# A change to a kernel

A Trainium2 kernel in raw Bass. Each change is traced through the code before it is run; then its result is given, and at the end why.

## The inputs

The reference program's inputs, by name, type and shape:

~~~text
x: float32 [1250, 512]
src: int32 [20000]
dst: int32 [20000]
edge_weight: float32 [20000]
node_vec1: float32 [1250, 1]
L0_gnn_W: float32 [512, 512]
L1_gnn_f_w1: float32 [64, 16]
L1_gnn_f_b1: float32 [16]
L1_gnn_f_w2: float32 [16, 16]
L1_gnn_f_b2: float32 [16]
L1_gnn_s1_w: float32 [4, 16, 512]
L1_gnn_s1_b: float32 [4, 512]
L1_gnn_b1_w: float32 [4, 16, 512]
L1_gnn_b1_b: float32 [4, 512]
L1_gnn_wq: float32 [4, 512, 512]
L1_gnn_bq: float32 [4, 512]
L1_gnn_wk: float32 [4, 512, 512]
L1_gnn_bk: float32 [4, 512]
L1_gnn_wv: float32 [4, 512, 512]
L1_gnn_bv: float32 [4, 512]
L1_gnn_wo: float32 [4, 512, 512]
L1_gnn_bo: float32 [4, 512]
L1_gnn_s2_w: float32 [4, 16, 512]
L1_gnn_s2_b: float32 [4, 512]
L1_gnn_b2_w: float32 [4, 16, 512]
L1_gnn_b2_b: float32 [4, 512]
L1_gnn_m_w1: float32 [4, 512, 512]
L1_gnn_m_b1: float32 [4, 512]
L1_gnn_m_w2: float32 [4, 512, 512]
L1_gnn_m_b2: float32 [4, 512]
L2_gnn_eps: float32 [1]
L2_gnn_W1: float32 [512, 512]
L2_gnn_b1: float32 [512]
L2_gnn_gamma1: float32 [512]
L2_gnn_beta1: float32 [512]
L2_gnn_W2: float32 [512, 512]
L2_gnn_b2: float32 [512]
L2_gnn_gamma2: float32 [512]
L2_gnn_beta2: float32 [512]
L3_gnn_Ws: float32 [8, 512, 64]
L3_gnn_Wb: float32 [8, 64]
L3_gnn_a_w: float32 [8, 128]
L3_gnn_a_b: float32 [8]
~~~

## The kernel

This version passes the check below. Parts that the changes do not touch are left out, as marked.

~~~python
from contextlib import ExitStack
import numpy as np
import concourse.bass as bass
from concourse import mybir
ALU = mybir.AluOpType
ACT = mybir.ActivationFunctionType
AX = mybir.AxisListType
F32 = mybir.dt.float32
F32R = mybir.dt.float32r
BF16 = mybir.dt.bfloat16
F16 = mybir.dt.float16
I32 = mybir.dt.int32
NODES, DIM, EDGES = 1250, 512, 20000
TILE = 125
TILES = NODES // TILE
ETILES = EDGES // TILE
SETS = 5
BAND = 32
BANDS = -(-NODES // BAND)
# ... lines 20 to 22 left out
CHUNKS = DIM // 128
BANK = 512
CUTS = [(0, 512), (512, 1024), (1024, NODES)]
MASKED = -1.0e30
EPS = 1e-5
LAYERS1, HEADS1, HDIM1 = 4, 4, 128
# ... lines 29 to 32 left out
def packer(nc, start):
    at = [start]
    def place(name, shape, dtype):
        size = int(np.prod(shape[1:])) * (2 if dtype in (BF16, F16) else 4)
        t = nc.alloc_sbuf_tensor_at(name, shape, dtype, offset=SBUF_BASE + at[0])
        at[0] += -(-size // 32) * 32
        return t
    return place
def edge_bands(nc, fx, psum, src, dst, weight, count_rows, x):
    with ExitStack() as ctx:
        def sem(name):
            return ctx.enter_context(nc.semaphore(name))
        place = packer(nc, WORK1)
# ... lines 46 to 48 left out
        cols = place("edge_columns", [128, 3, ETILES], F32)
        parts = place("weight_parts", [128, ETILES, 3], BF16)
# ... lines 51 to 95 left out
        def _(sp):
# ... lines 97 to 109 left out
        def _(pool):
# ... lines 111 to 120 left out
        def _(dve):
# ... lines 122 to 156 left out
            low = psum[0:BANDS, 3 * BANK:3 * BANK + ETILES]
            high = psum[0:BANDS, 4 * BANK:4 * BANK + ETILES]
# ... lines 159 to 217 left out
        def _(pe):
            pe.wait_ge(consts, 7)
            pe.wait_ge(floats, 6)
            for a in range(3):
                pe.transpose(psum[0:TILE, a * BANK:a * BANK + 128], rows_f[:, a, 0, :], ident[:, :]).then_inc(turned, 1)
# ... lines 223 to 273 left out
        def _(act):
# ... lines 275 to 293 left out
PLANE = CHUNKS * NODES * 4
LOGS_AT = 0
TURNED_AT = LOGS_AT + TILES * WIDE * 4
SLOT_A_AT = TURNED_AT + 2 * PLANE
SLOT_B_AT = SLOT_A_AT + PLANE
VALUES_AT = SLOT_B_AT + 4 * 5024
WORK_AT = VALUES_AT + TILES * DIM * 4
# ... lines 301 to 304 left out
LAST_AT = WORK_AT + TILES * DIM * 4 + 640
ROW_TAIL = 2 * CHUNKS * DIM * 4
PI = float(np.pi)
SPLIT_ROWS, LOW_ROWS = 48, 32
# ... lines 309 to 312 left out
        place = packer(nc, WORK_AT + TILES * DIM * 4)
        self.bias_a = place("score_bias_row", [128, HEADS3], F32)
        place = packer(nc, LAST_AT)
# ... lines 316 to 324 left out
        place = packer(nc, FIXED_AT)
# ... lines 326 to 337 left out
        self.qkb = place("head_biases", [128, 3, LAYERS1 * HEADS1], F32)
# ... lines 339 to 343 left out
        self.before = packer(nc, HEADW_AT)("layer_input", [128, TILES, DIM], F32)
# ... lines 345 to 347 left out
def wait_apart(eng, fx, sem, value):
    eng.wait_ge(sem, value)
    eng.sem_inc(fx.passed, 1)
# ... lines 351 to 354 left out
def norm_std(nc, fx, at, std_ready):
    nc.scalar.activation(fx.std[0:TILE, at:at + 1], fx.moments[0:TILE, at, 1:2], ACT.Sqrt,
                         bias=fx.eps[0:TILE, :]).then_inc(std_ready, 1)
# ... lines 358 to 367 left out
def first_layer(nc, fx, psum, log_rows, w0, noise, f_w1, f_b1, f_w2, f_b2, bq, bk, b1):
    with ExitStack() as ctx:
        def sem(name):
            return ctx.enter_context(nc.semaphore(name))
        place = packer(nc, TURNED_AT + TILES * WIDE * 4)
        sum_t = place("edge_sums_turned", [128, CHUNKS, NODES], F32)
        w_sb = place("first_weight", [128, CHUNKS, DIM], F32)
        place = packer(nc, VALUES_AT)
# ... lines 376 to 380 left out
        place = packer(nc, HEADW_AT)
# ... lines 382 to 409 left out
        def _(sp):
# ... lines 411 to 426 left out
        def _(pool):
# ... lines 428 to 433 left out
        def _(dve):
# ... lines 435 to 477 left out
        def _(act):
# ... lines 479 to 481 left out
            nc.scalar.activation(inner[:, :], psum[0:COND, 3 * BANK:3 * BANK + NODES], ACT.Silu,
                                 bias=fb1[:, :]).then_inc(inner_ready, 1)
            act.wait_ge(cond_prod, 1)
            nc.scalar.activation(plain[:, :], psum[0:96, 3 * BANK:3 * BANK + NODES], ACT.Identity, bias=fb2[:, :]).then_inc(cond_ready, 1)
            for t in range(TILES):
                if t >= 2:
                    act.wait_ge(log_ready, t - 1)
                nc.scalar.activation(logs[0:TILE, t % 2, :], fx.count_src[0:TILE, t, 0:NODES], ACT.Ln,
                                     bias=fx.tiny[0:TILE, :]).then_inc(log_plain, 1)
# ... lines 491 to 498 left out
        def _(pe):
# ... lines 500 to 523 left out
            for t in range(TILES):
                if t >= 2:
                    pe.wait_ge(added, t - 1)
                for c in range(CHUNKS):
                    mm = pe.matmul(psum[0:TILE, (6 + t % 2) * BANK:(7 + t % 2) * BANK],
                                   sum_t[:, c, t * TILE:(t + 1) * TILE], w_sb[:, c, :], start=(c == 0), stop=(c == CHUNKS - 1))
                mm.then_inc(prod, 1)
def three(pe, out, left, right, first, last):
    (lh, ll), (rh, rl) = left, right
    pe.matmul(out, lh, rh, start=first, stop=False, skip_group_check=True)
    pe.matmul(out, lh, rl, start=False, stop=False, skip_group_check=True)
    return pe.matmul(out, ll, rh, start=False, stop=last, skip_group_check=True)
def second_layer(nc, fx, psum, spill, count_rows, wq, wk, wv, wo, m1, m2, bv, bo, b2, s1, sb1, t1, tb1, s2, sb2, t2, tb2):
    with ExitStack() as ctx:
# ... lines 538 to 540 left out
        place = packer(nc, TURNED_AT)
        y_h = place("turned_high", [128, CHUNKS, NODES], F32R)
        y_l = place("turned_low", [128, CHUNKS, NODES], F32R)
# ... lines 544 to 555 stand in the diff
        hidden = packer(nc, VALUES_AT)("hidden_rows", [128, 2, CHUNKS, 250], F32)
        place = packer(nc, WORK_AT + TILES * DIM * 4)
        xn = place("normed_rows", [128, 2, DIM], F32)
        yr = place("conditioned_rows", [128, 2, DIM], F32)
        vf = place("value_rows", [128, 2, DIM], F32)
# ... lines 561 to 567 stand in the diff
        sw = place("condition_weight_parts", [96, 2, DIM], F32R)
        raw = place("condition_weights", [32, 2, DIM], F32)
        stage = place("weight_stage", [128, 2, DIM], F32)
        pair_y = (y_h, y_l)
# ... lines 572 to 579 left out
        w_ready = sem("w_ready")
# ... lines 581 to 595 left out
        y_low = sem("y_low")
# ... lines 597 to 601 left out
        proj_prod = sem("proj_prod")
        proj_high = sem("proj_high")
        proj_low = sem("proj_low")
# ... lines 605 to 609 left out
        parts_clear = sem("probability_parts_clear")
# ... lines 611 to 626 left out
        x_done = sem("x_done")
        x2_biased = sem("x2_biased")
# ... lines 629 to 637 stand in the diff
        PROJECT_AT = {AFTER + TILES: (0,), AFTER + TILES + 1: (1,), AFTER + TILES + 2: (2,), AFTER + TILES + 3: (3, 4, 5)}
        SPILLS = ((0, 4), (4, 8), (8, TILES))
        def bank(n):
            return psum[:, n * BANK:(n + 1) * BANK]
        def cols(t):
            return slice(t * TILE, (t + 1) * TILE)
# ... lines 644 to 649 left out
        def steps_of(bp, more):
            return range(0 if bp >= 0 else AFTER, AFTER + TILES + (more if bp < LAYERS1 - 1 else 0))
        def kept_rows(t):
            return early[0:TILE, t, :] if t < EARLY else fx.nodes[0:TILE, t, :]
        def score_bank(h, i):
            return 3 * ((h + i) % 2)
# ... lines 656 to 662 stand in the diff
            return rows.rearrange("p (d n) -> p d n", n=TILE)
        def row_scores(dve, scores, i, T, scale):
# ... lines 665 to 669 left out
        def row_mass(dve, i, T):
            m = fx.mass[0:TILE, i]
            dve.wait_ge(exped, T + 1)
            dve.tensor_scalar(m[:, 1:2], m[:, 0:1], 1e-30, None, ALU.max).then_inc(inverted, 1)
            dve.wait_ge(inverted, 2 * T + 1)
            dve.reciprocal(m[:, 2:3], m[:, 1:2]).then_inc(inverted, 1)
        block = ctx.enter_context(nc.Block())
        @block.sync
        def _(sp):
            def weight(b, i, src):
                sp.wait_ge(w_ready, 24 * b + i + 1)
                sp.dma_start(stage[:, i % 2, :] if len(src.shape) == 2 else
                             stage[:, i % 2, :].rearrange("p (c n) -> p c n", c=CHUNKS), src).then_inc(stage_loaded[i % 2], 16)
            def rows_of(w, b, c):
                return w[b:b + 1, c * 128:(c + 1) * 128, :].rearrange("a p n -> (a p) n")
            def head_of(w, b, h):
                return w[b:b + 1, :, h * HDIM1:(h + 1) * HDIM1].rearrange("a (c p) n -> p (a c) n", p=128)
            def condition(b, mats, ph):
                if b > 0 or ph == 1:
                    sp.wait_ge(conds_ready, 2 * b + ph)
                for k, (w, bias) in enumerate(mats):
                    sp.dma_start(raw[0:COND, k, :], w[b:b + 1].rearrange("a c n -> (a c) n")).then_inc(raw_loaded, 16)
                    sp.dma_start(raw[COND:COND + 1, k, :], bias[b:b + 1, :]).then_inc(raw_loaded, 16)
            def bias_row(out, v, b, n):
                if n > 0:
                    sp.wait_ge(bias_loaded, 16 * n)
                sp.dma_start(out[:, :], v[b:b + 1, :].broadcast_to([128, DIM])).then_inc(bias_loaded, 16)
            def block_inputs(b):
                condition(b, ((s1, sb1), (t1, tb1)), 0)
                for i in (0, 1):
                    weight(b, i, rows_of(wv, b, i))
                if b > 0:
                    sp.wait_ge(x2_biased, 10 * b)
                bias_row(row_a, bv, b, 3 * b)
# ... lines 704 to 710 stand in the diff
                        sp.dma_start(spill[b].rearrange("(t p) d -> p t d", p=TILE)[a:z, t0:t1_], fx.nodes[a:z, t0:t1_]).then_inc(x_spilled, 16)
            sp.wait_ge(w_ready, 2)
# ... lines 713 to 715 left out
            for b in range(LAYERS1):
                kept = spill[b].rearrange("(t p) d -> p t d", p=TILE)
                for h in range(HEADS1):
                    for i in range(TILES):
# ... lines 720 to 723 left out
                        sp.dma_start_transpose(pt[:, T % 2, 0:TILES], parts[:, T % 2, 0:TILES].rearrange("p d n -> p (d n)")).then_inc(high_turned[T % 2], 16)
                        sp.wait_ge(part_low, T + 1)
# ... lines 726 to 732 stand in the diff
                            condition(b, ((s2, sb2), (t2, tb2)), 1)
                        if h == HEADS1 - 1 and i == 3:
                            sp.wait_ge(proj_prod, 24 * b + 24)
# ... lines 736 to 740 left out
                for i in (2, 3):
                    weight(b, 12 + i, rows_of(wo, b, i))
                sp.wait_ge(o_done, 40 * b + 40)
                for k, t in enumerate(range(EARLY, TILES, 2)):
# ... lines 745 to 765 left out
        def _(pool):
            def split(b, i, high, low):
                st = stage[:, i % 2, :]
                wait_apart(pool, fx, stage_loaded[i % 2], 16 * (12 * b + i // 2 + 1))
                if len(high.shape) == 3:
                    st = st.rearrange("p (c n) -> p c n", c=CHUNKS)
                nc.gpsimd.tensor_copy(high, st).then_inc(split_high, 1)
                pool.wait_ge(split_high, 24 * b + i + 1)
                nc.gpsimd.tensor_tensor(low, st, high.bitcast(F32), ALU.subtract).then_inc(w_ready, 1)
            def condition(b, ph):
# ... lines 776 to 781 left out
                nc.gpsimd.tensor_tensor(sw[32:64], raw[:, :, :], sw[0:32].bitcast(F32), ALU.subtract).then_inc(conds_ready, 1)
# ... lines 783 to 785 left out
            for k in range(2):
                pool.memset(raw[:, k, :], 0.0).then_inc(w_ready, 1)
            pool.wait_ge(w_ready, 2)
            def between(bp):
                b = bp
                if b >= 0:
                    for i in range(12, 16):
                        pool.wait_ge(split_high, 24 * b + i + 1)
                        nc.gpsimd.tensor_tensor(wb[1][:, i - 12, :], stage[:, i % 2, :], wb[0][:, i - 12, :].bitcast(F32),
                                                ALU.subtract).then_inc(w_ready, 1)
# ... lines 796 to 819 left out
                    for i in range(4):
                        split(b, 20 + i, wb[0][:, i, :], wb[1][:, i, :])
# ... lines 822 to 824 left out
                if b < LAYERS1:
# ... lines 826 to 830 left out
                    for i in range(4):
                        split(b, i, wa[0][:, i, :], wa[1][:, i, :])
# ... lines 833 to 839 stand in the diff
                            pool.wait_ge(v_copied, 10 * b + i + 1)
                            nc.gpsimd.tensor_tensor(vf[0:TILE, i % 2, :], vf[0:TILE, i % 2, :], row_a[0:TILE, :],
                                                    ALU.add).then_inc(v_sum, 1)
                        if i >= 1:
                            t = i - 1
                            pool.wait_ge(v_high, 10 * b + t + 1)
                            nc.gpsimd.tensor_tensor(v_l[0:TILE, t, :], vf[0:TILE, t % 2, :], v_h[0:TILE, t, :],
                                                    ALU.subtract).then_inc(v_low, 1)
# ... lines 848 to 867 stand in the diff
            def modulation(b, ph, t):
                L = 20 * b + 10 * ph + t
# ... lines 870 to 872 left out
                for k in range(2):
                    mm = pe.matmul(bank(k)[0:TILE], fx.cond[:, cols(t)], sw[:, k, :], start=True, stop=True)
                mm.then_inc(mod_ready, 1)
            def turn_rows(b, ph, t):
                L = 20 * b + 10 * ph + t
                pe.wait_ge(y_ready, L + 1)
                if L >= 2:
                    pe.wait_ge(y_low, L - 1)
                for c in range(CHUNKS):
                    mm = pe.transpose(bank(4 * (t % 2) + 2)[:, c * TILE:(c + 1) * TILE], yr[0:TILE, t % 2, c * 128:(c + 1) * 128],
                                      fx.ident[0:TILE, 0:TILE])
                mm.then_inc(y_turned, 1)
            def rows_product(t, n, weights, split=None, attended=None):
                for c in range(CHUNKS):
                    if split is not None:
                        pe.wait_ge(w_ready, split + c + 1)
                    if attended is not None:
                        pe.wait_ge(att_low, attended + c + 1 + (t if c == CHUNKS - 1 else 0))
# ... lines 891 to 893 left out
            def hidden_half(b, k):
                n, half = k // 2, k % 2
                if k == 0:
                    pe.wait_ge(w_ready, 24 * b + 20 + 2)
                if half == 0:
                    pe.wait_ge(y_low, 20 * b + 10 + 2 * n + 2)
# ... lines 900 to 911 left out
            def second_rows(b, t):
                pe.wait_ge(h_low, 5 * b + t // 2 + 1)
                if t == 0:
                    pe.wait_ge(w_ready, 24 * b + 24 + 2)
                pe.wait_ge(*((residual, 10 * b + 9 + t) if t < 2 else (x_done, 10 * b + 10 + t - 1)))
                rows_product(t, 4 * (t % 2) + 3, wb).then_inc(m_prod, 1)
            def value_rows(b, t):
                pe.wait_ge(y_low, 20 * b + t + 1)
                if t >= 2:
                    pe.wait_ge(v_copied, 10 * b + t - 1)
# ... lines 922 to 948 stand in the diff
                        output_rows(bp, s)
                    if bp >= 0 and s >= AFTER and s - AFTER < TILES:
# ... lines 951 to 955 left out
                    if bp >= 0:
                        for k in HIDDEN_AT.get(s, ()):
                            hidden_half(bp, k)
# ... lines 959 to 965 stand in the diff
                    T = 40 * b + 10 * h + i
                    if i == 0 and h > 0:
                        pe.wait_ge(scored, T)
                        pe.wait_ge(proj_low, 24 * b + 6 * h + 5)
                    elif i >= 2:
# ... lines 971 to 980 stand in the diff
                    pe.wait_ge(high_turned[T % 2], 16 * (T // 2 + 1))
                    pe.wait_ge(low_turned[T % 2], 16 * (T // 2 + 1))
                    if h == HEADS1 - 1 and i > 0:
                        pe.wait_ge(o_done, T - 1)
                        pe.wait_ge(proj_low, 24 * b + 24)
                    elif T >= 1:
                        pe.wait_ge(o_done, T)
                    for d in range(TILES):
                        mm = three(pe, bank(weighted_bank(h, i))[:, 0:TILE], [p[0:TILE, d, h * HDIM1:(h + 1) * HDIM1] for p in (v_h, v_l)],
                                   [pt[0:TILE, T % 2, k * TILES + d, 0:TILE] for k in range(2)], d == 0, d == TILES - 1)
                    mm.then_inc(pv_done, 1)
                pe.wait_ge(proj_low, 24 * b + 6)
                pe.wait_ge(v_copied, 10 * b + 10)
# ... lines 994 to 1013 stand in the diff
        @block.scalar
        def _(act):
            def turned_high(b, ph, t):
                act.wait_ge(y_turned, 20 * b + 10 * ph + t + 1)
                nc.scalar.activation(y_h[:, :, cols(t)], bank(4 * (t % 2) + 2)[:, 0:4 * TILE].rearrange("p (c n) -> p c n", c=4),
# ... lines 1019 to 1022 left out
            def normed(b, ph, t):
                act.wait_ge(shift_ready, 20 * b + 10 * ph + t + 1)
                nc.scalar.activation(xn[0:TILE, t % 2, :], fx.nodes[0:TILE, t, :], ACT.Identity,
                                     bias=fx.shift[0:TILE, t % 2:t % 2 + 1],
                                     scale=fx.rstd[0:TILE, t % 2:t % 2 + 1]).then_inc(xn_ready, 1)
            def condition_high(b):
                act.wait_ge(raw_loaded, 128 * b + 64)
                if b > 0:
                    act.wait_ge(conds_ready, 2 * b)
# ... lines 1032 to 1043 stand in the diff
                    act.wait_ge(h_low, 5 * b + n - 1)
                for j in (2 * half, 2 * half + 1):
                    wait_apart(act, fx, h_prod, 10 * b + k + 1)
                    nc.scalar.activation(hidden[:, n % 2, j, :], bank(4 + half)[:, 256 * (j % 2):256 * (j % 2) + 250], ACT.Relu,
                                         bias=fx.qkb[:, 2, CHUNKS * b + j:CHUNKS * b + j + 1]).then_inc(h_rows, 1)
# ... lines 1049 to 1051 left out
            def between(bp):
# ... lines 1053 to 1055 left out
                for s in steps_of(bp, 5):
# ... lines 1057 to 1062 left out
                    if bp >= 0:
                        for k in HIDDEN_AT.get(s, ()):
                            hidden_rows(bp, k)
                    if b < LAYERS1:
# ... lines 1067 to 1075 left out
                        if 0 <= t < TILES:
                            act.wait_ge(v_prod, 10 * b + t + 1)
# ... lines 1078 to 1084 stand in the diff
                act.wait_ge(x_spilled, 96 * b + 96)
                def attended_high(c):
                    act.wait_ge(proj_prod, 24 * b + 24)
                    act.wait_ge(o_done, 40 * b + 10 * c + 10)
                    nc.scalar.activation(y_h[:, c, :], attended[:, c, :], ACT.Copy).then_inc(att_high, 1)
# ... lines 1090 to 1093 left out
                def exponentials(h, i):
                    T = 40 * b + 10 * h + i
                    act.wait_ge(peaked, T + 1)
                    nc.scalar.activation(prob[0:TILE, T % 2, :], prob[0:TILE, T % 2, :], ACT.Exp,
                                         bias=fx.peak[0:TILE, T % 2, 1:2],
                                         accum_out=fx.mass[0:TILE, i, 0:1]).then_inc(exped, 1)
                def high_part(h, i):
                    T = 40 * b + 10 * h + i
                    act.wait_ge(inverted, 2 * T + 2)
                    if T >= 2:
                        act.wait_ge(high_turned[T % 2], 16 * (T // 2))
                    nc.scalar.activation(parts[0:TILE, T % 2, 0:TILES, 0:TILE], by_tile(prob[0:TILE, T % 2, :]), ACT.Copy,
                                         scale=fx.mass[0:TILE, i, 2:3]).then_inc(part_high, 1)
                def attend(h, i):
                    T = 40 * b + 10 * h + i
                    act.wait_ge(pv_done, T + 1)
                    if h < HEADS1 - 1:
# ... lines 1111 to 1138 stand in the diff
                        attend(h, TILES - 2)
                        output_weights_high(14)
                        output_weights_high(15)
                        attend(h, TILES - 1)
            between(LAYERS1 - 1)
        @block.vector
        def _(dve):
# ... lines 1146 to 1156 left out
            def finish(b, ph, t):
# ... lines 1158 to 1162 left out
                dve.scalar_tensor_tensor(yr[0:TILE, t % 2, :], bank(0)[0:TILE], 1.0, xn[0:TILE, t % 2, :],
                                         ALU.add, ALU.mult).then_inc(finish_own, 1)
                dve.wait_ge(finish_own, L + 1)
                dve.tensor_tensor(yr[0:TILE, t % 2, :], yr[0:TILE, t % 2, :], bank(1)[0:TILE],
                                  ALU.add).then_inc(y_ready, 1)
            def turned_low(b, ph, t):
                dve.wait_ge(y_high, 20 * b + 10 * ph + t + 1)
# ... lines 1170 to 1182 stand in the diff
                dve.tensor_tensor(y_l[:, :, at], hidden[:, n % 2], y_h[:, :, at].bitcast(F32),
                                  ALU.subtract).then_inc(h_low, 1)
            def between(bp):
                for s in steps_of(bp, 5):
                    if norm_at(bp, s - 2):
                        finish(*norm_at(bp, s - 2))
                    if bp >= 0 and s < TILES:
# ... lines 1190 to 1193 left out
                        dve.tensor_tensor(fx.nodes[0:TILE, s, :], bank(4 * (s % 2) + 3)[0:TILE], kept_rows(s),
                                          ALU.add).then_inc(residual, 1)
                        dve.wait_ge(residual, 10 * bp + s + 1)
                    if bp >= 0 and s >= AFTER and s - AFTER < TILES:
# ... lines 1198 to 1200 left out
                        dve.tensor_tensor(fx.nodes[0:TILE, t, :], bank(4 * (t % 2) + 3)[0:TILE], fx.nodes[0:TILE, t, :],
                                          ALU.add).then_inc(x_done, 1)
                        dve.wait_ge(x_done, 10 * bp + 10 + t + 1)
# ... lines 1204 to 1209 left out
                    if bp >= 0:
                        for k in HIDDEN_AT.get(s - 1, ()):
# ... lines 1212 to 1218 stand in the diff
                dve.wait_ge(x_spilled, 96 * b + 96)
                dve.wait_ge(v_low, 10 * b + 10)
                def attended_low(c):
                    dve.wait_ge(att_high, 13 * b + c + 1)
                    dve.tensor_tensor(y_l[:, c, :], attended[:, c, :], y_h[:, c, :].bitcast(F32),
                                      ALU.subtract).then_inc(att_low, 1)
                def last_attended_low(i):
                    T = 40 * b + 10 * (HEADS1 - 1) + i
                    dve.wait_ge(att_high, 13 * b + HEADS1 + i)
                    dve.tensor_tensor(y_l[:, HEADS1 - 1, cols(i)], bank(weighted_bank(HEADS1 - 1, i))[:, 0:TILE], y_h[:, HEADS1 - 1, cols(i)].bitcast(F32),
                                      ALU.subtract).then_inc(att_low, 1)
                    dve.wait_ge(att_low, 13 * b + HEADS1 + i)
                    dve.sem_inc(o_done, 1)
                def low_part(h, i):
                    T = 40 * b + 10 * h + i
                    dve.wait_ge(part_high, T + 1)
                    if T >= 2:
                        dve.wait_ge(low_turned[T % 2], 16 * (T // 2))
                    dve.scalar_tensor_tensor(parts[0:TILE, T % 2, TILES:2 * TILES, 0:TILE], by_tile(prob[0:TILE, T % 2, :]),
                                             fx.mass[0:TILE, i, 2:3], parts[0:TILE, T % 2, 0:TILES, 0:TILE],
                                             ALU.mult, ALU.subtract).then_inc(part_low, 1)
                for h in range(HEADS1):
                    more = h < HEADS1 - 1
                    for i in range(TILES):
# ... lines 1243 to 1270 stand in the diff
def third_layer(nc, fx, lw, psum, count_rows, log_rows, eps, w1, b1, g1, be1, w2, b2, g2, be2, ws, wb, a_w, a_b):
    with ExitStack() as ctx:
        def sem(name):
            return ctx.enter_context(nc.semaphore("L2_" + name))
        before = fx.before
        counts = fx.count_dst
        place = packer(nc, TURNED_AT)
        plane = [place(f"batch_plane_{k}", [128, CHUNKS, NODES], F32) for k in range(2)]
        place = packer(nc, VALUES_AT)
        w = [place(f"batch_weight_{k}", [128, CHUNKS, DIM], F32) for k in range(2)]
# ... lines 1281 to 1286 left out
        weighted = place("score_vector_products", [128, DIM], F32)
# ... lines 1288 to 1298 left out
        def bank(n):
            return psum[:, n * BANK:(n + 1) * BANK]
        block = ctx.enter_context(nc.Block())
        @block.sync
        def _(sp):
# ... lines 1304 to 1312 left out
            sp.dma_start(lw.row_b[:, :], wb.rearrange("(a h) d -> a (h d)", a=1).broadcast_to([128, DIM])).then_inc(last_loaded, 16)
# ... lines 1314 to 1330 left out
        def _(dve):
# ... lines 1332 to 1374 left out
            for n in range(2 * CHUNKS):
# ... lines 1376 to 1391 left out
                dve.tensor_tensor(f[:, 3:4], lanes[:, 3 * k + 2, j:j + 1], f[:, 3:4], ALU.subtract).then_inc(b_aff, 1)
# ... lines 1393 to 1397 left out
            for i in range(TILES + 1):
                if i < TILES:
                    row = fx.nodes[0:TILE, i, :]
                    dve.wait_ge(turned, i + 1)
                    dve.tensor_tensor(row, bank(6 + i % 2)[0:TILE], row, ALU.add).then_inc(added, 1)
# ... lines 1403 to 1409 left out
        def _(act):
# ... lines 1411 to 1417 left out
            def apply(n):
# ... lines 1419 to 1421 left out
                nc.scalar.activation(affine[:, n % 2, 0:1], moments[:, n % 2, 1:2], ACT.Sqrt, bias=fx.eps[:, :]).then_inc(b_std, 1)
# ... lines 1423 to 1425 left out
            for n in range(2 * CHUNKS):
                k, j = n // CHUNKS, n % CHUNKS
                act.wait_ge(prod, CHUNKS + n + 1)
                nc.scalar.activation(plane[1 - k][:, j, :], region(n), ACT.Identity,
                                     bias=lanes[:, 3 * k, j:j + 1]).then_inc(copied, 1)
# ... lines 1431 to 1435 left out
        def _(pe):
# ... lines 1437 to 1467 left out
def fourth_layer(nc, fx, lw, psum, out):
    with ExitStack() as ctx:
        def sem(name):
            return ctx.enter_context(nc.semaphore("L3_" + name))
        WAYS, AHEAD, HALF = 2 * HEADS3, 6, TILES // 2
        STEPS, WIDTH = TILES * HEADS3, HDIM3 + 1
        place = packer(nc, LOGS_AT)
# ... lines 1475 to 1489 left out
        part = place("output_part", [128, 2, HALF, HDIM3], F32)
# ... lines 1491 to 1494 left out
        weighted = packer(nc, LAST_AT)("weighted_values_turned", [128, 2, NODES], F32)
# ... lines 1496 to 1505 left out
        offset_ready, scored, exped, pv = sem("offsets_ready"), sem("scored"), sem("exped"), sem("weighted")
# ... lines 1507 to 1510 left out
        def bank(n):
            return psum[:, n * BANK:(n + 1) * BANK]
        def cols(t):
            return slice(t * TILE, (t + 1) * TILE)
# ... lines 1515 to 1521 left out
        def _(sp):
            parts = ((0, HALF), (HALF, TILES - 2), (TILES - 2, TILES))
# ... lines 1524 to 1527 left out
            sp.wait_ge(stored, 16 * len(parts))
        @block.gpsimd
        def _(pool):
            pool.memset(values[:, :, :, HDIM3:WIDTH], 1.0).then_inc(ones_set, 1)
            def join(h, k):
                pool.wait_ge(parted, 2 * h + k + 1)
                at = fx.nodes[0:TILE, k * HALF:(k + 1) * HALF, h * HDIM3:(h + 1) * HDIM3]
                nc.gpsimd.tensor_tensor(at, at, part[0:TILE, k], ALU.add).then_inc(joined, 1)
# ... lines 1536 to 1548 left out
        def _(dve):
            high, low = fx.ident[0:SPLIT_ROWS, 0:WAYS], fx.ident[0:SPLIT_ROWS, LOW_ROWS:SPLIT_ROWS]
            dve.tensor_tensor(fold[:, :], high, low, ALU.add).then_inc(picked, 1)
# ... lines 1552 to 1555 left out
            dve.tensor_copy(bias_col[:, :], bank(2)[0:SPLIT_ROWS, 0:2]).then_inc(bias_ready, 1)
            at = slice(LOW_ROWS, SPLIT_ROWS)
            dve.wait_ge(rows_high, 1)
            dve.scalar_tensor_tensor(rows[at, :], region(3)[at], bias_col[at, 0:1], rows[at, :].bitcast(F32),
                                     ALU.add, ALU.subtract).then_inc(rows_ready, 1)
# ... lines 1561 to 1576 left out
            def shift_of(h):
# ... lines 1578 to 1586 left out
                dve.scalar_tensor_tensor(w, own, 0.2, r, ALU.mult, ALU.subtract).then_inc(shift_ready, 1)
# ... lines 1588 to 1643 left out
        def _(act):
# ... lines 1645 to 1667 left out
            for T in range(STEPS):
                h, j = T // TILES, T % TILES
                act.wait_ge(scored, T + 1)
                nc.scalar.activation(prob[0:TILE, T % 4, :], prob[0:TILE, T % 4, :], ACT.Exp,
                                     bias=column[0:TILE, j, HEADS3 + h:HEADS3 + h + 1], scale=1.0 / UNIT3).then_inc(exped, 1)
# ... lines 1673 to 1684 left out
        def _(pe):
# ... lines 1686 to 1796 left out
def graph_network(nc, t, out):
    fx = Fixed(nc)
    lw = LastWeights(nc)
    psum = nc.alloc_psum_tensor("psum", [128, 8 * BANK], F32)
# ... lines 1801 to 1830 left out
~~~

## The check

Each version is built for the chip and then run in the instruction-level simulator with its race detector on. The run must end, and the outputs must be finite and agree with the reference within bounds. A version can fail by a data race, a semaphore race, a deadlock, NaN or inf, wrong values, a read of memory that it has not written, or a refusal by the build. The simulator fills memory that was never written with NaN and refuses most reads of bytes that still belong to an earlier tile.

## Change 1, to the kernel above

~~~diff
--- before.py
+++ after.py
@@ -544,12 +544,15 @@
         place = packer(nc, SLOT_A_AT)
         wa = [place(f"slot_a_{p}", [128, CHUNKS, DIM], F32R) for p in ("high", "low")]
         row_a = place("slot_a_bias_row", [128, DIM], F32)
-        attended = packer(nc, SLOT_A_AT)("attended_turned", [128, HEADS1 - 1, NODES], F32)
+        place = packer(nc, SLOT_A_AT)
+        attended = place("attended_turned", [128, HEADS1 - 1, NODES], F32)
+        other_first = [place(f"other_first_keys_{p}", [128, CUTS[0][1]], F32R) for p in ("high", "low")]
         place = packer(nc, SLOT_B_AT)
         wb = [place(f"slot_b_{p}", [128, CHUNKS, DIM], F32R) for p in ("high", "low")]
         row_b = place("slot_b_bias_row", [128, DIM], F32)
         place = packer(nc, SLOT_B_AT)
-        qk = [[place(f"{w}_{p}", [128, NODES], F32R) for p in ("high", "low")] for w in ("queries", "keys")]
+        queries = [place(f"queries_{p}", [128, NODES], F32R) for p in ("high", "low")]
+        keys = [[place(f"keys_{k}_{p}", [128, z - a], F32R) for p in ("high", "low")] for k, (a, z) in enumerate(CUTS)]
         place = packer(nc, VALUES_AT)
         v_h = place("values_high", [128, TILES, DIM], BF16)
         v_l = place("values_low", [128, TILES, DIM], BF16)
@@ -561,7 +564,9 @@
         place = packer(nc, WORK_AT)
         prob = place("probabilities", [128, 2, NODES], F32)
         pt = place("turned_probability_parts", [128, 2, 2 * TILES, 128], BF16)
-        parts = packer(nc, WORK_AT + TILES * DIM * 4)("probability_parts", [128, 2, 2 * TILES, 128], BF16)
+        place = packer(nc, WORK_AT + TILES * DIM * 4)
+        parts = place("probability_parts", [128, 2, 2 * TILES, 128], BF16)
+        other_last = [place(f"other_last_keys_{p}", [128, NODES - CUTS[2][0]], F32R) for p in ("high", "low")]
         early = packer(nc, HEADW_AT)("early_rows", [128, EARLY, DIM], F32)
         hw = packer(nc, HEADW_AT)("head_weights", [128, 2, 2, CHUNKS, HDIM1], F32R)
         place = packer(nc, CONDS_AT + 5024)
@@ -629,9 +634,10 @@
         counts_loaded = sem("counts_loaded")
         stage_loaded = [stage_w0, stage_w1]
         GROUPS = TILES // 2
-        PROJECTIONS = ((0, 0), (0, 1), (1, 0), (1, 1), (1, 2), (0, 2))
-        PROJ_CUTS = ((0, 500), (500, 1000), (1000, NODES))
-        CUT_TILES = (4, 8, TILES)
+        FIRST_PROJECTIONS = ((0, 0), (1, 0), (0, 1), (1, 1), (1, 2), (0, 2))
+        PROJECTIONS = ((1, 0), (0, 0), (1, 2), (0, 1), (1, 1), (0, 2))
+        NEXT_AT = {3: 0, 5: 1, 6: 2, 8: 3, 9: 4}
+        CUT_TILES = (5, 9, TILES)
         STEPS, LAG = TILES * HEADS1, 3
         AFTER = TILES + 2
         HIDDEN_AT = {5: (0,), 6: (1,), 7: (2,), 8: (3,), 9: (4,), 10: (5,), 11: (6, 7), 12: (8,), 13: (9,)}
@@ -656,7 +662,20 @@
         def projection_bank(h, c):
             if h == 0:
                 return (3, 7)[c % 2]
-            return 7 if c in (0, 1, 5) else score_bank(h, 1) + c - 2
+            return score_bank(h, 1) if c == 4 else 7
+        def projection_of(h, c):
+            return (FIRST_PROJECTIONS if h == 0 else PROJECTIONS)[c]
+        def keys_of(h, cut):
+            if h % 2 == 1 and cut != 1:
+                return other_first if cut == 0 else other_last
+            return keys[cut]
+        def projected(h, c, part):
+            w, cut = projection_of(h, c)
+            return queries[part][:, CUTS[cut][0]:CUTS[cut][1]] if w == 0 else keys_of(h, cut)[part][:, :]
+        def projection_at(h, i):
+            if i == 0 and h > 0:
+                return h, 5
+            return (h + 1, NEXT_AT[i]) if h < HEADS1 - 1 and i in NEXT_AT else None
         def weighted_bank(h, i):
             return 6 + i % 2 if h == HEADS1 - 1 else 6
         def by_tile(rows):
@@ -704,7 +723,7 @@
                 for i in (2, 3):
                     weight(b, i, rows_of(wv, b, i))
                 for i in range(4):
-                    weight(b, 4 + i, head_of((wq, wk)[i % 2], b, i // 2))
+                    weight(b, 4 + i, head_of((wk, wq)[i % 2], b, i // 2))
                 for t0, t1_ in SPILLS:
                     sp.wait_ge(x_done, 10 * b + t1_)
                     for a, z in ROW_PARTS:
@@ -726,7 +745,7 @@
                         sp.dma_start_transpose(pt[:, T % 2, TILES:], parts[:, T % 2, TILES:].rearrange("p d n -> p (d n)")).then_inc(low_turned[T % 2], 16)
                         if h < HEADS1 - 2 and i in (5, 8):
                             k = 8 + 2 * h + (i == 8)
-                            weight(b, k, head_of((wq, wk)[k % 2], b, h + 2))
+                            weight(b, k, head_of((wk, wq)[k % 2], b, h + 2))
                         if h == HEADS1 - 2 and i in (5, 8):
                             weight(b, 12 + (i == 8), rows_of(wo, b, int(i == 8)))
                         if h == 0 and i == 2:
@@ -833,7 +852,7 @@
                     if b > 0:
                         pool.wait_ge(residual, 10 * b)
                     for i in (0, 1):
-                        split(b, 4 + i, hw[:, 0, i], hw[:, 1, i])
+                        split(b, 4 + i, hw[:, 0, 1 - i], hw[:, 1, 1 - i])
                     pool.wait_ge(bias_loaded, 48 * b + 16)
                     for i in range(TILES + 1):
                         if i < TILES:
@@ -848,20 +867,18 @@
             for b in range(LAYERS1):
                 between(b - 1)
                 pool.wait_ge(v_low, 10 * b + 10)
-                pool.memset(parts[96:128], 0.0).then_inc(parts_clear, 1)
-                pool.wait_ge(parts_clear, 2 * b + 1)
-                pool.memset(parts[:, :, :, TILE:128], 0.0).then_inc(parts_clear, 1)
+                if b == 0:
+                    pool.memset(parts[96:128], 0.0).then_inc(parts_clear, 1)
+                    pool.wait_ge(parts_clear, 1)
                 for h in range(HEADS1 - 1):
-                    if h == 0:
-                        pool.wait_ge(parts_clear, 2 * b + 2)
                     if h == 1:
                         pool.wait_ge(mod_ready, 20 * b + 10)
                         pool.wait_ge(w_ready, 24 * b + 2 + 8)
                         condition(b, 1)
                     for k in range(2):
                         i = 6 + 2 * h + k
-                        pool.wait_ge(proj_prod, 24 * b + 6 * h + 6)
-                        split(b, i, hw[:, 0, i % 2], hw[:, 1, i % 2])
+                        pool.wait_ge(proj_prod, 24 * b + 6 * h + (5 + k if h > 0 else 6))
+                        split(b, i, hw[:, 0, 1 - k], hw[:, 1, 1 - k])
             between(LAYERS1 - 1)
         @block.tensor
         def _(pe):
@@ -922,27 +939,25 @@
                 elif b > 0:
                     pe.wait_ge(h_rows, 20 * b)
                 rows_product(t, 4 + t % 2, wa, 24 * b + 2 if t == 0 else None).then_inc(v_prod, 1)
-            def project(b, h, chunks):
-                for c in chunks:
-                    w, cut = PROJECTIONS[c]
-                    a, z = PROJ_CUTS[cut]
+            def project(b, h, c):
+                w, cut = projection_of(h, c)
+                a, z = CUTS[cut]
+                if h == 0:
                     if c == 0:
-                        pe.wait_ge(w_ready, 24 * b + 6 + 2 * h + 2)
-                    if h == 0:
-                        pe.wait_ge(y_low, 20 * b + CUT_TILES[cut])
-                        pe.wait_ge(*((x_done, 10 * b + 9 + c) if c < 2 else (proj_low, 24 * b + c - 1)))
-                    elif c == 0:
-                        pe.wait_ge(proj_low, 24 * b + 6 * h)
-                    elif c == 1:
-                        pe.wait_ge(proj_low, 24 * b + 6 * h + 1)
-                    elif c == 2:
+                        pe.wait_ge(w_ready, 24 * b + 6 + 2)
+                    pe.wait_ge(y_low, 20 * b + CUT_TILES[cut])
+                    pe.wait_ge(*((x_done, 10 * b + 9 + c) if c < 2 else (proj_low, 24 * b + c - 1)))
+                else:
+                    if c < 2:
+                        pe.wait_ge(w_ready, 24 * b + 6 + 2 * h + 1 + c)
+                    if c == 4:
                         pe.wait_ge(scored, 40 * b + 10 * h - 1)
-                    elif c == 5:
-                        pe.wait_ge(proj_low, 24 * b + 6 * h + 2)
-                    for k in range(CHUNKS):
-                        mm = three(pe, bank(projection_bank(h, c))[:, 0:z - a], [hw[:, p, w, k, :] for p in range(2)],
-                                   [p[:, k, a:z] for p in pair_y], k == 0, k == CHUNKS - 1)
-                    mm.then_inc(proj_prod, 1)
+                    else:
+                        pe.wait_ge(proj_low, 24 * b + 6 * h + min(c, 4))
+                for k in range(CHUNKS):
+                    mm = three(pe, bank(projection_bank(h, c))[:, 0:z - a], [hw[:, p, w, k, :] for p in range(2)],
+                               [p[:, k, a:z] for p in pair_y], k == 0, k == CHUNKS - 1)
+                mm.then_inc(proj_prod, 1)
             def between(bp):
                 for s in steps_of(bp, 4):
                     if bp >= 0 and s < TILES:
@@ -959,7 +974,8 @@
                     if bp < LAYERS1 - 1:
                         if 0 <= s - AFTER - 4 < TILES:
                             value_rows(bp + 1, s - AFTER - 4)
-                        project(bp + 1, 0, PROJECT_AT.get(s, ()))
+                        for c in PROJECT_AT.get(s, ()):
+                            project(bp + 1, 0, c)
             for b in range(LAYERS1):
                 between(b - 1)
                 def scores(h, i):
@@ -971,10 +987,10 @@
                         pe.wait_ge(scored, T - 1)
                     if i == TILES - 2:
                         pe.wait_ge(proj_low, 24 * b + 6 * h + 6)
-                    for a, z in CUTS:
+                    for cut, (a, z) in enumerate(CUTS):
                         at = BANK * score_bank(h, i)
-                        mm = three(pe, psum[0:TILE, at + a:at + z], [p[:, cols(i)] for p in qk[0]],
-                                   [p[:, a:z] for p in qk[1]], True, True)
+                        mm = three(pe, psum[0:TILE, at + a:at + z], [p[:, cols(i)] for p in queries],
+                                   [p[:, :] for p in keys_of(h, cut)], True, True)
                     mm.then_inc(qk_done, 1)
                 def weighted(h, i):
                     T = 40 * b + 10 * h + i
@@ -994,20 +1010,14 @@
                 for h in range(HEADS1):
                     for i in range(TILES):
                         scores(h, i)
+                        if projection_at(h, i):
+                            project(b, *projection_at(h, i))
                         if i >= LAG:
                             weighted(h, i - LAG)
-                        if h < HEADS1 - 1 and i in (5, 8):
-                            project(b, h + 1, (int(i == 8),))
-                        if i == 0 and h > 0:
-                            weighted(h - 1, TILES - 2)
-                            project(b, h, (5,))
-                            weighted(h - 1, TILES - 1)
-                    if h < HEADS1 - 1:
-                        project(b, h + 1, (2, 3, 4))
-                        weighted(h, TILES - 3)
-                    else:
-                        for i in range(TILES - LAG, TILES):
-                            weighted(h, i)
+                        elif h > 0:
+                            weighted(h - 1, i - LAG + TILES)
+                for i in range(TILES - LAG, TILES):
+                    weighted(HEADS1 - 1, i)
                 pe.wait_ge(scored, 40 * b + 40)
                 pe.wait_ge(o_done, 40 * b + 40)
             between(LAYERS1 - 1)
@@ -1032,12 +1042,11 @@
                     act.wait_ge(mod_ready, 20 * b)
                 nc.scalar.activation(sw[64:96], raw[:, :, :], ACT.Copy).then_inc(cond_own, 1)
                 nc.scalar.activation(sw[0:32], raw[:, :, :], ACT.Copy).then_inc(cond_own, 1)
-            def projected_high(b, h, chunks):
-                for c in chunks:
-                    w, (a, z) = PROJECTIONS[c][0], PROJ_CUTS[PROJECTIONS[c][1]]
-                    wait_apart(act, fx, proj_prod, 24 * b + 6 * h + c + 1)
-                    nc.scalar.activation(qk[w][0][:, a:z], bank(projection_bank(h, c))[:, 0:z - a], ACT.Identity,
-                                         bias=fx.qkb[:, w, HEADS1 * b + h:HEADS1 * b + h + 1]).then_inc(proj_high, 1)
+            def projected_high(b, h, c):
+                w, cut = projection_of(h, c)
+                wait_apart(act, fx, proj_prod, 24 * b + 6 * h + c + 1)
+                nc.scalar.activation(projected(h, c, 0), bank(projection_bank(h, c))[:, 0:CUTS[cut][1] - CUTS[cut][0]], ACT.Identity,
+                                     bias=fx.qkb[:, w, HEADS1 * b + h:HEADS1 * b + h + 1]).then_inc(proj_high, 1)
             def hidden_rows(b, k):
                 n, half = k // 2, k % 2
                 if n >= 2 and half == 0:
@@ -1078,7 +1087,8 @@
                             if t >= 2:
                                 act.wait_ge(v_low, 10 * b + t - 1)
                             nc.scalar.activation(vf[0:TILE, t % 2, :], bank(4 + t % 2)[0:TILE], ACT.Copy).then_inc(v_copied, 1)
-                        projected_high(b, 0, PROJECT_AT.get(s, ()))
+                        for c in PROJECT_AT.get(s, ()):
+                            projected_high(b, 0, c)
             for b in range(LAYERS1):
                 between(b - 1)
                 act.wait_ge(v_low, 10 * b + 10)
@@ -1111,28 +1121,25 @@
                         nc.scalar.activation(attended[:, h, cols(i)], bank(weighted_bank(h, i))[:, 0:TILE], ACT.Copy).then_inc(o_done, 1)
                     else:
                         nc.scalar.activation(y_h[:, h, cols(i)], bank(weighted_bank(h, i))[:, 0:TILE], ACT.Copy).then_inc(att_high, 1)
-                act.wait_ge(parts_clear, 2 * b + 2)
+                act.wait_ge(parts_clear, 1)
                 for h in range(HEADS1):
                     more = h < HEADS1 - 1
                     for i in range(TILES):
                         if i >= 1:
                             high_part(h, i - 1)
+                        elif h > 0:
+                            high_part(h - 1, TILES - 1)
                         exponentials(h, i)
+                        if projection_at(h, i):
+                            projected_high(b, *projection_at(h, i))
                         if i >= LAG:
                             attend(h, i - LAG)
-                        if more and i in (6, 9):
-                            projected_high(b, h + 1, (int(i == 9),))
-                        if i == 0 and h > 0:
-                            attend(h - 1, TILES - 2)
-                            projected_high(b, h, (5,))
-                            attend(h - 1, TILES - 1)
+                        elif h > 0:
+                            attend(h - 1, i - LAG + TILES)
                         if not more and i < HEADS1 - 1:
                             attended_high(i)
-                    high_part(h, TILES - 1)
-                    if more:
-                        projected_high(b, h + 1, (2, 3, 4))
-                        attend(h, TILES - 3)
-                    else:
+                    if not more:
+                        high_part(h, TILES - 1)
                         output_weights_high(12)
                         output_weights_high(13)
                         attend(h, TILES - 3)
@@ -1170,13 +1177,12 @@
                 dve.tensor_tensor(y_l[:, :, cols(t)], bank(4 * (t % 2) + 2)[:, 0:4 * TILE].rearrange("p (c n) -> p c n", c=4),
                                   y_h[:, :, cols(t)].bitcast(F32), ALU.subtract).then_inc(y_low, 1)
             dve.memset(fx.peak[0:1, 0, 0:1], 0.0).then_inc(x_done, TILES)
-            def projected_low(b, h, chunks):
-                for c in chunks:
-                    w, (a, z) = PROJECTIONS[c][0], PROJ_CUTS[PROJECTIONS[c][1]]
-                    dve.wait_ge(proj_high, 24 * b + 6 * h + c + 1)
-                    dve.scalar_tensor_tensor(qk[w][1][:, a:z], bank(projection_bank(h, c))[:, 0:z - a],
-                                             fx.qkb[:, w, HEADS1 * b + h:HEADS1 * b + h + 1], qk[w][0][:, a:z].bitcast(F32),
-                                             ALU.add, ALU.subtract).then_inc(proj_low, 1)
+            def projected_low(b, h, c):
+                w, cut = projection_of(h, c)
+                dve.wait_ge(proj_high, 24 * b + 6 * h + c + 1)
+                dve.scalar_tensor_tensor(projected(h, c, 1), bank(projection_bank(h, c))[:, 0:CUTS[cut][1] - CUTS[cut][0]],
+                                         fx.qkb[:, w, HEADS1 * b + h:HEADS1 * b + h + 1], projected(h, c, 0).bitcast(F32),
+                                         ALU.add, ALU.subtract).then_inc(proj_low, 1)
             def hidden_low(b, n):
                 at = slice(250 * n, 250 * n + 250)
                 dve.wait_ge(h_high, 5 * b + n + 1)
@@ -1212,7 +1218,8 @@
                             if k % 2 == 1:
                                 hidden_low(bp, k // 2)
                     if bp < LAYERS1 - 1:
-                        projected_low(bp + 1, 0, PROJECT_AT.get(s - 1, ()))
+                        for c in PROJECT_AT.get(s - 1, ()):
+                            projected_low(bp + 1, 0, c)
             dve.wait_ge(x_done, TILES)
             for b in range(LAYERS1):
                 between(b - 1)
@@ -1243,28 +1250,27 @@
                         T = 40 * b + 10 * h + i
                         if i >= 1:
                             row_mass(dve, i - 1, T - 1)
+                            if projection_at(h, i - 1):
+                                projected_low(b, *projection_at(h, i - 1))
+                        elif h > 0:
+                            row_mass(dve, TILES - 1, T - 1)
+                            projected_low(b, *projection_at(h - 1, TILES - 1))
                         wait_apart(dve, fx, qk_done, T + 1)
                         if T >= 2:
                             dve.wait_ge(part_low, T - 1)
                         at = BANK * score_bank(h, i)
                         row_scores(dve, psum[0:TILE, at:at + NODES], i, T, HDIM1 ** -0.5)
-                        if i == 0 and h > 0:
-                            projected_low(b, h, (5,))
                         if i >= 1:
                             low_part(h, i - 1)
-                        if more and i == 7:
-                            projected_low(b, h + 1, (0,))
+                        elif h > 0:
+                            low_part(h - 1, TILES - 1)
                         if not more and 1 <= i <= HEADS1 - 1:
                             attended_low(i - 1)
                         if not more and i > LAG:
                             last_attended_low(i - LAG - 1)
-                    row_mass(dve, TILES - 1, T)
-                    if more:
-                        projected_low(b, h + 1, (1,))
-                    low_part(h, TILES - 1)
-                    if more:
-                        projected_low(b, h + 1, (2, 3, 4))
-                    else:
+                    if not more:
+                        row_mass(dve, TILES - 1, T)
+                        low_part(h, TILES - 1)
                         for i in range(TILES - LAG - 1, TILES):
                             last_attended_low(i)
             between(LAYERS1 - 1)
~~~

### Trace

1. Hunks in order.
- Allocation: `other_first` follows `attended` in slot A. `qk` becomes `queries` and three per-cut `keys` pairs in slot B. `other_last` follows `parts`.
- Constants: two projection orders, `NEXT_AT`, cuts from `CUTS`, `CUT_TILES` (5, 9, 10).
- Helpers: `projection_bank`, `keys_of`, `projected`, `projection_at`.
- SP: `wk` is now loaded before `wq`, twice.
- Pool: `hw` index 1-i; `parts` cleared only in block 0, partitions 96:128; split waits 5+k.
- PE: `project` takes one chunk; scores use split keys; weighted rows carry over heads.
- ACT and DVE: the same schedule, high and low parts; `parts_clear` wait becomes 1.

2. Space. `attended` is 15000 bytes, padded to 15008; `other_first` takes 2 x 2048, ending at 19104, below PLANE = 20000. Slot B: 2 x 5024 + 4 x 2048 + 2 x 928 = 20096 = 4 x 5024, an exact fit. `parts` is 2 x 20 x 128 x 2 = 10240; `other_last` ends at 12096, inside the 12288 bytes already used by `xn`, `yr`, `vf`. No new extent.

3. Lifetimes of the new overlays. `other_last` lies on `vf` slot 1 and `other_first` on `wa` low and `row_a` (16384..18432). The first write is head 1's c=0, at step 3 of head 0. ACT has by then passed `act.wait_ge(v_low, 10 * b + 10)`, so the value matmuls, the `row_a` adds and the `vf` reads are over. After head 3, ACT reaches `output_weights_high(12)` only behind `high_part(h, 9)`, hence behind the last scores. A refill of slot A through Pool's `split_high` waits follows that. Which row the `bo` and `b2` loads target, and when, is in omitted lines; nothing printed refills `row_a` during attention.

4. Is each overwritten operand free? For head h+1:
- c=0, key cut 0, i=3: the alternate buffer. Odd heads use `other_first`, even ones `keys[0]`.
- c=1, query 0:512, i=5: tiles 0 to 4 (500..625 last) read it; score 5 is already issued.
- c=2, key cut 2, i=6: alternate buffer.
- c=3, query 512:1024, i=8: tile 8 (1000..1125) is the last reader, issued just before.
- c=4, key cut 1, i=9: score 9 of head h precedes.
- c=5, query 1024:1250, step 0 of the next head: tiles 8 and 9 precede.

ACT writes only after `proj_prod`. PE matmuls complete in program order, as the Trainium skill's TensorE page states, so the increment covers the older score reads.

5. Are the new values there before use? `scores(h, 0)` waits `proj_low` 6h+5, all three keys and query cuts 0 and 1. Tile 8 waits 6h+6, query cut 2. Head 0 also passes `proj_low` 24b+6. Its c=0 waits `y_low` 5 (512 columns need tiles 0..4), cut 1 waits 9, cut 2 waits 10; at s = AFTER+12 the value row t=8 already needed `y_low` 9. No reader runs ahead.

6. PSUM. A 512-wide output fills exactly one bank. Bank 7 serves c=0,1,2,3,5: the waits are 6h, 6h+1, 6h+2, 6h+3 and 6h+4, each the preceding bank-7 user's low part. c=4 uses `score_bank(h, 1)`, last held by score (h-1, 8), closed by `scored` 10h-1. `scores(h, 1)` returns there after 6h+5. In head 3 bank 7 becomes a weighted bank at odd i; `proj_low` 24b+24 is waited first. Two engines never meet in a bank × quadrant, the collision the Trainium skill's PSUM page warns of.

7. Weights. Item 4 is `wk` and goes to `hw[:, 0, 1]`; item 5 is `wq`, index 0; items 6..11 agree with 1-k. Item 6 makes `w_ready` 24b+9 = 24b+6+2+1, the wait of h=1, c=0; c=1 waits 24b+10. Item 8 overwrites the key weights after `proj_prod` 24b+11, when keys c=0,2,4 of head 1 are done. Item 9 waits 24b+12 for the last query. For h=2, c=0 waits 24b+11, item 8. Stage slots keep i%2.

8. Deadlock at a head seam. DVE at (h,0): `row_mass` of tile 9, then c=4 low, before waiting for score (h,0). ACT gave c=4 high right after `exponentials(h-1, 9)`. PE issued c=4 after score (h-1,9) on `scored` 10h-1, already reached. PE then waits for c=4 low; the chain moves. c=5 high comes at ACT (h,0) after the exponential and low at DVE (h,1) through `projection_at(h, i - 1)`. A middle trip, i=6: c=2 waits for c=1 low, done by DVE at the start of i=6 from ACT's step 5. SP loads item 10 at h=1, i=5 behind item 8's split, which needs c=4 of head 1, issued at the end of head 0. No cycle.

9. Carried tiles. At i=0,1,2 both PE and ACT take tiles 7,8,9 of the previous head, so `pv_done` and `o_done` stay in order. `attend(2, 9)` falls at (3,2), just before `attended_high(2)`, whose `o_done` 40b+30 is thereby met. ACT's `att_high` counts 1,2,3 precede `attend(3, 0)` at i=3. DVE's `o_done` additions follow `att_high` 4, hence after ACT's last one. `weighted(3, 2)` at PE i=5 needs `o_done` from DVE's i=4. The last `mass` entry is read before its reuse ten tiles later, and `prob` is protected by DVE's `part_low` T-1.

10. Pads of `parts`. Columns 125..127 on partitions 0..124 are no longer zeroed, yet both transposes read all 128. Are they written? `xn`, `yr` and `vf` slot 0 cover 10240 bytes on these partitions in every block, so yes. Partitions 125..127 are zeroed in block 0 and the printed `xn`, `yr`, `vf` writes stop at TILE. The transposed pads land in `pt` rows or columns 125..127, while `weighted` reads `pt[0:TILE, ..., 0:TILE]`. So they cannot reach a result. The leftover float32 halves read as bf16 may form NaN patterns in a DMA; whether the check objects to that is not shown, and the Trainium skill does not say.

11. `parts_clear`. One counted increment at b=0, then Pool waits 1 and ACT waits 1: met for all blocks. In b>0, ACT's `v_low` wait orders its `parts` writes after the old row buffers' readers.

12. Weighing. Lifetimes, counts, banks and seams agree. The riskiest new access is the transpose reading uncleared pads; the slice `0:TILE` in `weighted` keeps them out of values, though a NaN seen in transit would be the first failure if the check catches it. The second risk is an unprinted bias-row load over `other_first`. The forecast is a pass.

Verdict before the run: it passes the check (chance of passing: 70 in 100).

### Result

The version read memory that it had not written, or went out of bounds.

~~~text
RuntimeError: Attempt to read data for sbuf tensor probability_parts_10885 (id: 94) accessed memory that's potentially conflicting with
  - normed_rows_10880 (line 37, 
~~~

## Trying a fix

The message refuses a read of `probability_parts` because some bytes belong to `normed_rows`, allocated at line 37 (`place`); the rest is cut. Both start at WORK_AT + TILES * DIM * 4. `xn` spans bytes 0..4095; the first pad of `parts`, columns 125..127, is bytes 250..255. The norm writes `xn[0:TILE]`, then `high_part` and `low_part` rewrite only columns 0..124, but `sp.dma_start_transpose` reads all 128. Deleting `pool.memset(parts[:, :, :, TILE:128], 0.0)` left those pads foreign on partitions 0..124. Step 10 called them written, but by another tensor. A repair must rewrite them in every block, after `v_low` and before the transposes. Partitions 125..127 keep block 0's clear under every printed row write, so that saving stays; ACT's count becomes b + 2.

~~~diff
--- before.py
+++ after.py
@@ -871,4 +871,5 @@
                     pool.memset(parts[96:128], 0.0).then_inc(parts_clear, 1)
                     pool.wait_ge(parts_clear, 1)
+                pool.memset(parts[:, :, :, TILE:128], 0.0).then_inc(parts_clear, 1)
                 for h in range(HEADS1 - 1):
                     if h == 1:
@@ -1122,5 +1123,5 @@
                     else:
                         nc.scalar.activation(y_h[:, h, cols(i)], bank(weighted_bank(h, i))[:, 0:TILE], ACT.Copy).then_inc(att_high, 1)
-                act.wait_ge(parts_clear, 1)
+                act.wait_ge(parts_clear, b + 2)
                 for h in range(HEADS1):
                     more = h < HEADS1 - 1
~~~

The pads belong to `parts` again before ACT's first part, and the transposes follow the parts. Counts are 2 after block 0 and one more per block, matching b + 2; the next increment follows ACT's wait through `v_low`. No space is added. The remaining risks are a left-out writer on partitions 125..127 in later blocks and an unprinted bias load over `other_first`. A pass is more likely than not. Chance of passing: 77 in 100.

The patched version passed the check.

The pass confirms that rewriting the column pads in each block ends the refused read, and that the counts b + 2 are met; the patched version was not run on a chip. It cures the fault and gives up the removal of the clear of those columns in each block. "left those pads foreign on partitions 0..124" holds from block 1 on: in block 0, `pool.memset(parts[96:128], 0.0)` had covered 96..127. Neither hunk was tested alone.

## Why change 1 failed

The check's text gives the rule: most reads of bytes that still belong to an earlier tile are refused. Before the change, a clear in every block and ACT's wait for `2 * b + 2` protected the transposes' reads of the pads.

On a chip the stale pads land where `weighted` does not read, since it takes `pt[0:TILE, ..., 0:TILE]`; no printed line carries them into a result. Likely only the checker objects (not run).

The trace in hindsight. Step 10 is the false step. It found the exact bytes, asked "Are they written?" and answered "`xn`, `yr` and `vf` slot 0 cover 10240 bytes on these partitions in every block, so yes". That counts writes under other names. The removed memset and the full-width transpose source showed the failure before the run. The step then turned to NaN patterns and to whether values reach a result, neither of which excuses the read itself.

Step 11's "met for all blocks" is right as a count but misses that the old waits, `2 * b + 2`, belonged to a clear needed again in each block. Step 12 ranked the place first but named the wrong mechanism. The patched version keeps the single clear of partitions 96..127, so that part of the change was sound in this check.

To carry over. When a change removes a memset over a buffer that overlays other named buffers, check that every byte of each full-width read, here a DMA transpose with padding, was last written under the reader's own name, and is written again in each block in which another buffer has overwritten it, even if the padding never reaches a result.
